# A change to a kernel

A Trainium2 kernel in raw Bass. Each change is traced through the code before it is run; then its result is given, and at the end why.

## The inputs

From the reference program:

~~~python
kernel_name = 'mk_prb_d2_jaxref_r8_5f08c1'
~~~

The reference program's inputs, by name, type and shape:

~~~text
L0_attn_x: float32 [1, 2048, 256]
L0_attn_Wqk: float32 [256, 256]
L0_attn_bqk: float32 [256]
L0_attn_Wv: float32 [256, 256]
L0_attn_bv: float32 [256]
L0_attn_Wu: float32 [256, 256]
L0_attn_bu: float32 [256]
L0_attn_Wo: float32 [256, 256]
L0_attn_bo: float32 [256]
L0_attn_ln_g: float32 [256]
L0_attn_ln_b: float32 [256]
L0_ffn_router_weight: float32 [8, 256]
L0_ffn_sh_gate: float32 [1024, 256]
L0_ffn_sh_up: float32 [1024, 256]
L0_ffn_sh_down: float32 [256, 1024]
L0_ffn_r_gate: float32 [128, 256]
L0_ffn_r_up: float32 [128, 256]
L0_ffn_r_down: float32 [256, 128]
L1_attn_W_q: float32 [256, 256]
L1_attn_W_dkv: float32 [64, 256]
L1_attn_W_uk: float32 [256, 64]
L1_attn_W_uv: float32 [256, 64]
L1_attn_W_o_w: float32 [256, 256]
L1_attn_W_o_b: float32 [256]
L1_ffn_gate_w: float32 [704, 256]
L1_ffn_up_w: float32 [704, 256]
L1_ffn_down_w: float32 [256, 704]
L1_ffn_gate_s: float32 [704]
L1_ffn_up_s: float32 [704]
L1_ffn_down_s: float32 [256]
~~~

## The kernel

This version passes the check below. Parts that the changes do not touch are left out, as marked.

~~~python
from contextlib import ExitStack
import concourse.bass as bass
from concourse import mybir
F32 = mybir.dt.float32
F32R = mybir.dt.float32r
BF16 = mybir.dt.bfloat16
ALU = mybir.AluOpType
ACT = mybir.ActivationFunctionType
AX_X = mybir.AxisListType.X
P = 128
T = 2048
D = 256
HEADS = 16
DH = D // HEADS
BLK = 512
NB = T // BLK
TPB = BLK // P
KD = D // P
INTER = 1024
MS = INTER // P
M0 = MS + 1
NR = 8
LAT = 64
M1 = 6
EPS = 1e-5
PAIRS = HEADS // 2
STACK = 3 * DH
QK_SCALE = 1.0 / DH ** 0.5
HI, LO = 0, 1
PASSES = ((HI, HI), (HI, LO), (LO, HI))
NEG = -1e30
RIGHT = "right"
LEADS, LAG = (8, 10, 12, 16), 3
STAGED = 16 * 6
NSTK = 4
RAW1 = KD * 512 + KD * 264 + KD * D + 2 * KD * M0 * P + M0 * D
RAW2 = KD * D + KD * 2 * LAT + 2 * D + 2 * KD * M1 * P + M1 * D + KD * D
def tally(plan, signals):
    count, table = {}, {}
    for step in plan:
        for name, n in signals[step[0]]:
            count[name] = count.get(name, 0) + n
            table[name, step] = count[name]
    return table
def stage1_plan():
    plan = [("ln", 0), ("w", 0), ("w", 1), ("T", 0, 0), ("T", 0, 1), ("wp", 2), ("proj", 0), ("w", 3), ("proj", 1),
            ("proj", 2), ("w", 4), ("proj", 3), ("w", 5), ("xb", 0)]
    for b in range(NB):
        for i in range(TPB):
            if b:
                plan.append(("proj", TPB * b + i))
            plan += [("ffn", b, 2 * i), ("ffn", b, 2 * i + 1)]
            if i == 1 and b + 1 < NB:
                plan += [("ln", b + 1), ("xb", b + 1)]
        if b + 1 < NB:
            plan += [("T", b + 1, 0), ("ffn", b, MS), ("comb", b), ("kv", b), ("T", b + 1, 1)]
            plan += [("down", TPB * b + i) for i in range(TPB)]
    b = NB - 1
    plan.remove(("ffn", b, 2 * TPB - 1))
    plan += [("kv", b), ("ffn", b, 2 * TPB - 1), ("kvx",), ("qT", 0, 0), ("ffn", b, MS), ("comb", b), ("qT", 0, 1)]
    plan += [("out", 0, 0), ("out", 0, 1)] + [("down", TPB * b + i) for i in range(3)]
    plan += [("oT", 0, 0), ("down", T // P - 1), ("oT", 0, 1), ("wo", 0, 0), ("wo", 0, 1), ("ln2", 0), ("into2",)]
    return plan
SIGNALS1 = {
    "into2": [("ones_set", 2), ("vv_set", 2)], "into3": [("slot_zero", 5)], "spare": [("slot_zero", 5)],
    "w": [("w_hi", 1), ("w_lo", 1)],
    "wp": [("w_hi", 1), ("wp_lo", 1)],
    "ln": [("stats", TPB), ("aggr", TPB), ("vareps", 1), ("rstd", 1), ("ln_done", TPB)],
    "xb": [("xb_done", 1)],
    "T": [("T_done", 1), ("T_hi", 1), ("T_lo", 1)],
    "proj": [("proj_done", 1), ("z_done", 2), ("top_done", 1), ("zrelu", 1), ("act_z", 2), ("q_done", 1), ("zt", 1), ("quv", 2)],
    "ffn": [("gu_done", 1), ("tanh_done", 1), ("w_done", 1), ("h_raw", 1), ("h_hi", 1), ("h_lo", 1)],
    "kv": [("kv_done", 1)],
    "comb": [("gap", 1), ("egap", 1), ("comb_step", 3)],
    "down": [("down_done", 1), ("routed", 1), ("res_done", 1)],
}
def stage2_plan():
    def chain(b):
        return {"qT": [("qT", b, 0)], "qT'": [("qT", b, 1)], "out": [("out", b, 0)], "out'": [("out", b, 1)],
                "oT": [("oT", b, 0)], "oT'": [("oT", b, 1)], "wo": [("wo", b, 0)],
                "wo'": [("wo", b, 1), ("ln2", b), ("xb2", b)], "xT": [("xT", b, 0)], "xT'": [("xT", b, 1)]}
    plan = [("xb2", 0), ("xT", 0, 0), ("w2", 0), ("xT", 0, 1), ("w2", 1), ("w2", 2), ("w2", 3), ("w2s",), ("w2p", 5), ("w2", 4)]
    for b in range(NB):
        nxt = chain(b + 1) if b + 1 < NB else dict.fromkeys(chain(0), [])
        plan += [("q", b, 0)] + nxt["qT"]
        if b == 0:
            plan += [("w2d",), ("w2", 6), ("w2p", 7)]
        plan += [("f1", b, 0), ("q", b, 1), ("st", b, 0)] + nxt["qT'"]
        plan += [("f1", b, 1), ("c", b)] + nxt["out"] + nxt["out'"]
        if b == NB - 1:
            plan += [("spare",), ("ld", 0, 0), ("ld", 0, 1)]
        plan += [("f1", b, 2), ("v", b, 0), ("f1", b, 3), ("k", b, 0)] + nxt["oT"] + [("f1", b, 4), ("k", b, 1)]
        plan += [("st", b, 1)] + nxt["oT'"] + [("f1", b, 5)] + nxt["wo"] + nxt["wo'"] + [("v", b, 1), ("d1", b, 0)]
        plan += nxt["xT"] + [("d1", b, 1)] + nxt["xT'"]
    return plan
# ... lines 96 to 117 left out
def stage3_plan():
    steps = [(j, p) for j in range(NB) for p in range(PAIRS)]
    maxima, ends, begins, turn = [], [], [], []
    for n, s in enumerate(steps):
        begins.append(len(maxima))
        if n < NSTK:
            maxima.append(("ld", *s))
        for n, unit in enumerate((i, c, e) for i in range(TPB) for c in range(s[0] + 1) for e in range(2)):
            maxima.append(("mx", *s, *unit))
            if n == 3:
                maxima += turn
        turn = [("mt", *s)]
        maxima.append(("mr", *s))
        ends.append(len(maxima) + 6)
    maxima += turn
    plan, done, products, extras = [], 0, [], []
    for n, s in enumerate(steps):
        count = TPB * (s[0] + 1)
        for kt in range(count):
            after = ends[n + 1] - ends[n] if n + 1 < len(steps) else 0
            goal = min(len(maxima), ends[n] + LEADS[s[0]] + kt * after // count)
            if n + NSTK < len(steps):
                goal = min(goal, begins[n + NSTK])
            goal = max(done, goal)
            half = max((done + goal) // 2, min(goal, ends[n]))
            plan += maxima[done:half]
            plan.append(("sxd" if kt >= TPB * s[0] else "sx", *s, kt))
            if kt == count - 1 and n + NSTK < len(steps):
                plan.append(("ld", *steps[n + NSTK]))
            plan += maxima[half:goal]
            done = goal
            products.append(("pv", *s, kt))
            if len(products) > LAG:
                step = products.pop(0)
                plan.append(step)
                if step[3] == TPB * (step[1] + 1) - 1:
                    plan.append(("cx", *step[1:3]))
                    extras.append(("ct", *step[1:3]))
                    if step[2] == PAIRS - 1:
                        extras += [(kind, step[1], i) for i in range(TPB) for kind in ("fa", "fb")]
                elif extras:
                    plan.append(extras.pop(0))
    plan += products + extras
    plan += [("cx", *steps[-1]), ("ct", *steps[-1])] + [(k, NB - 1, i) for i in range(TPB) for k in ("fa", "fb")]
    return plan
def whole_plan():
    plan2, plan3 = stage2_plan(), stage3_plan()
    loads = [s for s in plan3 if s[0] == "ld" and s[1] == 0 and s[2] < NSTK]
    first = ("sxd", 0, 0, 0)
    plan3 = [s for s in plan3 if s not in loads and s != first]
    cut = plan3.index(("mx", 0, 2, 0, 0, 0))
    head, plan3 = plan3[:cut], plan3[cut:]
    b = NB - 1
    take = lambda n: [head.pop(0) for _ in range(min(n, len(head)))]
    plan = []
    for s in plan2:
        if s == ("d1", b, 1):
            plan.append(first)
        plan.append(s)
        if s in (("f1", b, 3), ("k", b, 0), ("f1", b, 4), ("k", b, 1), ("f1", b, 5)):
            plan += take(4)
        if s == ("v", b, 1):
            plan += take(len(head))
    return stage1_plan() + plan + [("into3",)] + loads[2:] + plan3
SIGNALS3 = {
    "ld": [],
    "mx": [("mx_done", 1), ("mx_red", 1)],
    "mr": [("m_all", 1)],
    "mt": [("m_turned", 1), ("m_neg", 1)],
    "sx": [("s_done", 1), ("p_exp", 1)],
    "sxd": [("s_done", 1), ("p_exp", 1), ("p_masked", 1)],
    "pv": [("pv_done", 1)],
    "cx": [("cx_out", 1)],
    "ct": [("cx_turned", 1), ("cx_rden", 1), ("cx_norm", 2)],
    "fa": [("fin_turned", 1), ("fin_hi", 1), ("fin_lo", 1)],
    "fb": [("fin_done", 1), ("fin_sum", 1)],
}
def build(nc, A, out):
    plan3 = stage3_plan()
    plan = whole_plan()
    at = tally(plan, {**SIGNALS1, **SIGNALS2, **SIGNALS3})
    def before(step, kinds, n=1):
        where = plan.index(step) if step else len(plan)
        for s in reversed(plan[:where]):
            if s[0] in kinds:
                n -= 1
                if n == 0:
                    return s
        return None
    ctx = ExitStack()
    with ctx:
        def sb(name, shape, dt=F32, scope=ctx, side=None):
            return scope.enter_context(nc.sbuf_tensor(name, shape, dt, side=side))
        x = sb("x_res", [P, T // P, D])
        ident = sb("ident", [P, P])
# ... lines 213 to 251 left out
        s23 = ExitStack()
        vv = sb("vv", [P, T // P, HEADS, 32], F32, s23)
        wo1 = sb("wo1", [P, 2, KD, D], F32R, s23)
# ... lines 255 to 276 left out
        s2.close()
        s12.close()
        early = ExitStack()
        ks01 = sb("ks01", [P, 2, T], F32R, early, RIGHT)
        qs02 = sb("qs02", [P, 3, 2, BLK], F32R, early, RIGHT)
        cmask = sb("cmask", [P, BLK], F32, early, RIGHT)
        junk = sb("junk", [P, 2, BLK], BF16, early, RIGHT)
        mT = sb("mT", [2 * TPB, 2, P], F32R, early, RIGHT)
        mxp = sb("mxp", [P, 2, 2 * TPB, NB], F32, early, RIGHT)
        mall = sb("mall", [P, 2, 2 * TPB], F32, early, RIGHT)
        pr = sb("pr", [P, 4, 2, BLK], F32, early, RIGHT)
        ks23 = sb("ks23", [P, 2, T], F32R, s23)
        qs3 = sb("qs3", [P, 2, BLK], F32R, s23)
        ks = [ks01[:, 0, :], ks01[:, 1, :], ks23[:, 0, :], ks23[:, 1, :]]
        qs = [qs02[:, 0], qs02[:, 1], qs02[:, 2], qs3[:]]
        cxT = sb("cxT", [P, 2, 2 * P], F32, s23)
        rden = sb("rden", [P, 2, 2, 4], F32, s23)
        cx = sb("cx", [P, 2, TPB, D], F32, s23)
        fT = sb("fT", [P, 2, KD, P], F32R, s23)
        yo = sb("yo", [P, 2, D], F32, s23)
        s23.close()
        early.close()
        bank = [ctx.enter_context(nc.psum_tensor(f"bank{i}", [P, 512], F32)) for i in range(4)]
        pairA = ctx.enter_context(nc.psum_tensor("pairA", [P, 2, 512], F32))
        pairB = ctx.enter_context(nc.psum_tensor("pairB", [P, 2, 512], F32))
        gu = [pairA, pairB]
        scr_q = nc.dram_tensor("scr_q", [HEADS, STACK + 1, T], F32, kind="Internal").ap()
        scr_k = nc.dram_tensor("scr_k", [HEADS, STACK + 1, T], F32, kind="Internal").ap()
        names = {n for sig in (SIGNALS1, SIGNALS2, SIGNALS3) for v in sig.values() for n, _ in v}
        names |= {"x_first", "x_rest", "z_bias_in", "qv_in", "gate_up_in", "down_in", "const_in", "mhalf_set",
                  "small2_in", "large2_in", "vec2_in", "ones_set", "ones_stored", "vv_set", "cmask_in", "ident_in", "slot_zero"}
        names |= {f"staged{b}{which}" for b in range(NB) for which in range(2)}
        names |= {f"stack_in{i}" for i in range(NSTK)} | {f"{n}{i}" for n in ("m_row", "fin_stored") for i in range(2)}
        S = {n: ctx.enter_context(nc.semaphore(n)) for n in sorted(names)}
        def wait(eng, name, step):
            eng.wait_ge(S[name], at[name, step])
        def wait_stacks(eng, j, p):
            s = j * PAIRS + p
            eng.wait_ge(S[f"stack_in{s % NSTK}"], 64 * (s // NSTK + 1))
        def wait_row(eng, s):
            eng.wait_ge(S[f"m_row{s % 2}"], 32 * (s // 2 + 1))
        def last(kind):
            return before(None, (kind,))
        def stage1_over(eng):
            for name, kinds in (("down_done", "down"), ("kv_done", "kv"), ("res_done", "down"), ("h_hi", "ffn"),
                                ("h_lo", "ffn"), ("act_z", "proj"), ("quv", "proj"), ("q_done", "proj"), ("egap", "comb")):
                wait(eng, name, last(kinds))
        def stage2_over(eng):
            for name, kinds in (("nat_done", "d1"), ("nat_free", "d1"), ("col_lo", "k"), ("T2_hi", "xT"), ("T2_lo", "xT"),
                                ("h2_hi", "f1"), ("h2_lo", "f1"), ("o_gate", "out")):
                wait(eng, name, last(kinds))
            for which in range(2):
                eng.wait_ge(S[f"staged{NB - 1}{which}"], STAGED)
        def product(pe, out, lhsT, rhs, n, start=True, stop=True):
            steps = [(k, a, b) for k in range(n) for a, b in PASSES]
            for i, (k, a, b) in enumerate(steps):
                mm = pe.matmul(out, lhsT(a, k), rhs(b, k), start=start and i == 0, stop=stop and i == len(steps) - 1)
            return mm
        def tiles(i, w=P):
            return slice(i * w, (i + 1) * w)
        def landing(raw, shapes):
            at, views = 0, []
            for k, n in shapes:
                views.append(raw[:, at:at + k * n].rearrange("p (k n) -> p k n", k=k))
                at += k * n
            return views
        split1 = [wqv, wur, wg, wup, wdn, wo0]
        raw1v = landing(raw1, [(t.shape[2], t.shape[3]) for t in split1])
        scale1 = [1.0, 1.0, 1.0, 1.0, 0.5, 1.0]
        source1 = ["w_qv", "w_ur", "w_gate", "w_up", "w_down", "w_o"]
        arrived1 = [("qv_in", 32)] * 2 + [("gate_up_in", 32)] * 2 + [("down_in", 32)] * 2
        split2 = [wq1, wc1, wk1, wv1, wg1, wu1, wd1, wo1]
        raw2v = landing(raw2, [(KD, D), (KD, 2 * LAT), (1, D), (1, D), (KD, M1 * P), (KD, M1 * P), (M1, D), (KD, D)])
        arrived2 = [("small2_in", 64)] * 4 + [("large2_in", 64)] * 4
        source2 = ["w_q1", "w_c1", "w_k1", "w_v1", "w_gate1", "w_up1", "w_down1", "w_o1"]
        def halves2(i):
            if i in (2, 3):
                return raw2v[i][0:LAT, 0, :], split2[i][:, HI, :], split2[i][:, LO, :]
            return raw2v[i], split2[i][:, HI], split2[i][:, LO]
        bank_kv, bank_T, bank_n = bank[0], bank[1], bank[2:4]
        shared_free = {"T": "T_lo", "qT": "T2_lo", "oT": "T2_lo", "xT": "T2_lo",
                       "mt": "m_neg", "ct": "cx_norm", "fa": "fin_lo", "fb": "fin_sum"}
        nat_free = {"proj": "z_done", "down": "res_done", "out": "nat_free", "wo": "nat_free", "v": "nat_free",
                    "d1": "nat_free", "mx": "mx_red"}
        turn_of = {"down": "down_done", "mx": "mx_done"}
        def nat_bank(step):
            return None if step[0] == "proj" else (at[turn_of.get(step[0], "nat_done"), step] - 1) % 2
        nat_users = {}
        holder = [None, None]
        for s in plan:
            if s[0] in nat_free:
                mine = (0, 1) if nat_bank(s) is None else (nat_bank(s),)
                nat_users[s] = [h for i, h in enumerate(holder) if i in mine and h]
                for i in mine:
                    holder[i] = s
        def wait_nat(pe, step):
            for user in nat_users[step]:
                wait(pe, nat_free[user[0]], user)
        def wait_shared(pe, step):
            prev = before(step, tuple(shared_free))
            if prev:
                wait(pe, shared_free[prev[0]], prev)
        block = ctx.enter_context(nc.Block())
        @block.sync
        def _(sp):
# ... lines 382 to 408 left out
            for step in plan:
# ... lines 410 to 417 left out
                elif step[0] == "ld":
# ... lines 419 to 426 left out
                        sp.dma_start(cmask[:], A["causal"]).then_inc(S["cmask_in"], 16)
                    if s < NSTK:
                        sp.wait_ge(S["slot_zero"], (2, 4, 6, 10)[s])
                    else:
                        jj, pp = divmod(s - NSTK, PAIRS)
                        wait(sp, "s_done", ("sxd", jj, pp, TPB * (jj + 1) - 1))
                    for e in range(2):
                        sp.dma_start(ks[s % NSTK][64 * e:64 * e + STACK + 1, 0:(j + 1) * BLK].bitcast(F32),
                                     scr_k[2 * p + e, :, 0:(j + 1) * BLK]).then_inc(S[f"stack_in{s % NSTK}"], 16)
                        sp.dma_start(qs[s % NSTK][64 * e:64 * e + STACK + 1, e, :].bitcast(F32),
                                     scr_q[2 * p + e, :, tiles(j, BLK)]).then_inc(S[f"stack_in{s % NSTK}"], 16)
                elif step[0] == "mt":
                    _, j, p = step
                    s = j * PAIRS + p
                    wait(sp, "m_neg", step)
                    for e in range(2):
                        sp.dma_start(qs[s % NSTK][64 * e + STACK:64 * e + STACK + 1, e, :].bitcast(F32),
                                     mT[TPB * e:TPB * (e + 1), s % 2, :].bitcast(F32)).then_inc(S[f"m_row{s % 2}"], 16)
                elif step[0] == "fb":
                    _, j, i = step
                    wait(sp, "fin_sum", step)
                    sp.dma_start(out_v[:, TPB * j + i, :], yo[:, i % 2, :]).then_inc(S[f"fin_stored{i % 2}"], 16)
            for parity in range(2):
                sp.wait_ge(S[f"fin_stored{parity}"], 16 * (T // P // 2))
        @block.tensor
        def _(pe):
            def turn(psum, src, i):
                return pe.transpose(psum, src, ident[:])
            pe.wait_ge(S["ident_in"], 16)
            scores = 0
            for step in plan:
                kind = step[0]
                if kind == "into2":
                    stage1_over(pe)
                elif kind == "into3":
                    stage2_over(pe)
                    wait(pe, "w2p_lo", ("w2p", 7))
# ... lines 464 to 470 left out
                elif kind == "proj":
# ... lines 472 to 478 left out
                    product(pe, bank_n[0][:], lhs, lambda a, k: wqv[:, a, k, :], KD)
                    product(pe, bank_n[1][:, 0:264], lhs, lambda a, k: wur[:, a, k, :], KD).then_inc(S["proj_done"], 1)
                elif kind == "ffn":
                    _, b, m = step
# ... lines 483 to 486 left out
                    if f >= 2:
                        wait(pe, "h_raw", ("ffn", *divmod(f - 2, M0)))
                    rhs = lambda a, k: xT1[:, a, k, :]
                    product(pe, gu[f % 2][:, 0, :], lambda a, k: wg[:, a, k, tiles(m)], rhs, KD)
                    product(pe, gu[f % 2][:, 1, :], lambda a, k: wup[:, a, k, tiles(m)], rhs, KD).then_inc(S["gu_done"], 1)
                elif kind == "kv":
                    b = step[1]
                    for i in range(TPB):
                        n = TPB * b + i
                        wait(pe, "quv", ("proj", n))
                        wait(pe, "q_done", ("proj", n))
                        for hf in range(2):
                            mm = pe.matmul(bank_kv[:, tiles(hf)], qn[:, n, tiles(hf)], vn[:, b % 2, i, tiles(hf)],
                                           start=(n == 0 and hf == 0), stop=(n == T // P - 1), skip_group_check=True)
                    mm.then_inc(S["kv_done"], 1)
                elif kind == "down":
                    n = step[1]
                    b, i = divmod(n, TPB)
                    wait(pe, "h_lo", ("ffn", b, MS))
                    wait_nat(pe, step)
                    if n == 0:
# ... lines 508 to 510 left out
                    product(pe, o[:, D:], lambda a, m: hT1[:, a, MS, tiles(i)], lambda a, m: wdn[:, a, MS, :], 1)\
                        .then_inc(S["down_done"], 1)
                elif kind in ("qT", "oT", "xT"):
                    _, b, k = step
# ... lines 515 to 520 left out
                        src = qn[:, TPB * b + i, tiles(k)] if kind == "qT" else on[:, i, tiles(k)]
                        mm = turn(bank_T[:, tiles(i)], src, i)
                    mm.then_inc(S["T2_done"], 1)
                elif kind in ("out", "wo", "v", "d1"):
# ... lines 525 to 527 left out
                    if kind == "out":
                        wait(pe, "kv_lo", ("kvx",))
                        wait(pe, "T2_lo", ("qT", b, 1))
                    if kind == "wo":
                        wait(pe, "T2_lo", ("oT", b, 1))
# ... lines 533 to 555 left out
                elif kind in ("q", "c", "k"):
                    b = step[1]
                    prev = before(step, ("q", "c", "k"))
                    if prev:
                        wait(pe, "col_lo", prev)
                    else:
                        wait(pe, "kv_raw", ("kvx",))
                    rhs = lambda a, k: xT2[:, a, k, :]
                    if kind == "q":
# ... lines 565 to 588 left out
                elif kind == "mx":
# ... lines 590 to 594 left out
                    pe.matmul(bank_n[nat_bank(step)][:, 0:w], qs[slot][:, e, tiles(i)], ks[slot][:, c * BLK:c * BLK + w],
                              start=True, stop=True).then_inc(S["mx_done"], 1)
                elif kind == "mt":
                    _, j, p = step
# ... lines 599 to 616 left out
                elif kind == "pv":
# ... lines 618 to 620 left out
                    off = max(0, kt - TPB * j) * P
                    wait(pe, "p_masked" if own[0] == "sxd" else "p_exp", own)
                    if kt == 0 and (j or p):
                        wait(pe, "cx_out", before(step, ("cx",)))
                    elif kt == 0:
                        wait(pe, "col_lo", last("k"))
                        wait(pe, "nat_free", last("v"))
                    todo = [(e, hf) for hf in range(2) for e in range(2) if off < (hf + 1) * 2 * P]
                    for e, hf in todo:
                        lo = max(off, hf * 2 * P)
                        c = 2 * e + hf
                        mm = pe.matmul(bank[0][32 * c:32 * c + 32, lo - hf * 2 * P:2 * P], vv[:, kt, 2 * p + e, :],
                                       pr[:, g % 4, e, lo:(hf + 1) * 2 * P], start=(kt == 0),
                                       stop=(kt == TPB * j + 2 * hf + 1))
                    mm.then_inc(S["pv_done"], 1)
                elif kind == "ct":
                    _, j, p = step
                    wait(pe, "cx_out", ("cx", j, p))
                    wait_shared(pe, step)
                    for t in range(2):
                        mm = pe.transpose(bank[1][:, tiles(t)], cxT[:, p % 2, tiles(t)], ident[:])
                    mm.then_inc(S["cx_turned"], 1)
                elif kind == "fa":
                    _, j, i = step
                    wait(pe, "cx_norm", ("ct", j, PAIRS - 1))
                    wait_shared(pe, step)
                    for k in range(KD):
                        mm = pe.transpose(bank[1][:, tiles(k)], cx[:, j % 2, i, tiles(k)], ident[:])
                    mm.then_inc(S["fin_turned"], 1)
                elif kind == "fb":
                    _, j, i = step
                    wait(pe, "fin_lo", ("fa", j, i))
                    wait_shared(pe, step)
                    product(pe, bank[1][:, 0:D], lambda a, k: fT[:, a, k, :], lambda a, k: wo1[:, a, k, :], KD)\
                        .then_inc(S["fin_done"], 1)
        @block.scalar
        def _(act):
            for step in plan:
                kind = step[0]
                if kind == "into2":
                    stage1_over(act)
                elif kind == "into3":
                    stage2_over(act)
                elif kind in ("w", "wp"):
                    i = step[1]
                    act.wait_ge(S[arrived1[i][0]], arrived1[i][1])
                    act.activation(split1[i][:, HI], raw1v[i], ACT.Copy, scale=scale1[i]).then_inc(S["w_hi"], 1)
                elif kind == "T":
                    _, b, k = step
                    wait(act, "T_done", step)
                    if b:
                        wait(act, "gu_done", ("ffn", b - 1, MS))
                    act.activation(xT1[:, HI, k, :], bank_T[:], ACT.Copy).then_inc(S["T_hi"], 1)
                elif kind == "proj":
                    n = step[1]
                    wait(act, "z_done", step)
                    if n >= 2:
                        wait(act, "quv", ("proj", n - 2))
                        wait(act, "q_done", ("proj", n - 2))
                    act.activation(ez[:, n % 2, :], z[:, n % 2, 0:D], ACT.Exp).then_inc(S["act_z"], 1)
                    act.activation(tz[:, n % 2, :], z[:, n % 2, D:3 * D], ACT.Tanh, scale=0.5).then_inc(S["act_z"], 1)
                elif kind == "ffn":
# ... lines 683 to 685 left out
                    if f >= 2:
                        wait(act, "h_raw", ("ffn", *divmod(f - 2, M0)))
                    act.activation(tg1[:, f % 2, :], gu[f % 2][:, 0, :], ACT.Tanh, scale=0.5).then_inc(S["tanh_done"], 1)
                    wait(act, "h_raw", step)
# ... lines 690 to 692 left out
                    if b:
                        wait(act, "down_done", ("down", TPB * b - 1))
                    act.activation(hT1[:, HI, m, :], hr1[:, f % 2, :], ACT.Copy).then_inc(S["h_hi"], 1)
                elif kind == "comb":
                    b = step[1]
                    wait(act, "gap", step)
                    act.activation(gate[:, 1, tiles(b, TPB)], gate[:, 0, tiles(b, TPB)], ACT.Exp).then_inc(S["egap"], 1)
                elif kind in ("w2", "w2p"):
                    raw, hi, lo = halves2(step[1])
                    act.wait_ge(S[arrived2[step[1]][0]], arrived2[step[1]][1])
                    if step[1] == 6:
                        wait(act, "down_scaled", ("w2d",))
                    act.activation(hi, raw, ACT.Copy).then_inc(S["w2_hi"], 1)
                elif kind == "kvx":
                    wait(act, "kv_raw", step)
                    act.activation(kvb[:, HI], kvr[:], ACT.Copy).then_inc(S["kv_hi"], 1)
                elif kind in ("qT", "oT", "xT"):
                    _, b, k = step
                    wait(act, "T2_done", step)
                    if kind == "qT" and b == 0:
                        wait(act, "proj_done", last("proj"))
                    to = xT2 if kind == "xT" else qT2
                    act.activation(to[:, HI, k, :], bank_T[:], ACT.Copy).then_inc(S["T2_hi"], 1)
                elif kind in ("q", "k"):
                    _, b, hf = step
                    wait(act, "col_done", step)
                    prev = before(step, ("st",))
                    if prev:
                        act.wait_ge(S["staged{}{}".format(*prev[1:])], STAGED)
                    elif hf == 0:
                        wait(act, "w2_lo", ("w2", 4))
                    act.activation(qks[:, HI, hf, :], bank[0][:], ACT.Copy).then_inc(S["col_hi"], 1)
                elif kind == "c":
                    wait(act, "col_done", step)
                    act.activation(cT[0:LAT, HI, :], bank[0][0:LAT, :], ACT.Copy).then_inc(S["col_hi"], 1)
                elif kind == "f1":
                    _, b, m = step
# ... lines 730 to 741 left out
                    if b:
                        wait(act, "nat_done", ("d1", b - 1, 1))
                    act.activation(hT2[:, HI, m, :], hr2[:, f % 2, :], ACT.Copy).then_inc(S["h2_hi"], 1)
                elif kind == "mt":
                    _, j, p = step
                    s = j * PAIRS + p
                    if s == 0:
                        wait(act, "nat_free", last("out"))
                    wait(act, "m_turned", step)
                    if s >= 2:
# ... lines 752 to 754 left out
                elif kind in ("sx", "sxd"):
# ... lines 756 to 758 left out
                    wait(act, "s_done", step)
                    if g == 0:
                        wait(act, "nat_free", last("wo"))
                        wait(act, "nat_done", last("wo"))
                    if g >= 4:
                        act.wait_ge(S["pv_done"], g - 3)
                    act.activation(pr[:, g % 4, :, off:], gu[g % 2][:, :, off:], ACT.Exp, scale=QK_SCALE)\
                        .then_inc(S["p_exp"], 1)
                elif kind == "cx":
                    _, j, p = step
                    wait(act, "pv_done", ("pv", j, p, TPB * (j + 1) - 1))
                    s = j * PAIRS + p
                    if s >= 2:
                        wait(act, "cx_turned", ("ct", *divmod(s - 2, PAIRS)))
                    act.activation(cxT[:, p % 2, :], bank[0][:, 0:2 * P], ACT.Copy).then_inc(S["cx_out"], 1)
                elif kind == "fa":
                    _, j, i = step
                    wait(act, "fin_turned", step)
                    prev = before(step, ("fb",))
                    if prev:
                        wait(act, "fin_done", prev)
                    act.activation(fT[:, HI], bank[1][:, 0:D].rearrange("p (k t) -> p k t", k=KD), ACT.Copy)\
                        .then_inc(S["fin_hi"], 1)
        @block.vector
        def _(dve):
            def normalise(which, source, to, count, sems, waits):
                stats, aggr, eps, rs, done = sems
                for i in range(count):
                    dve.bn_stats(stat[:, which, i, :], source(i)).then_inc(S[stats], 1)
                dve.wait_ge(S[stats], waits[stats])
                for i in range(count):
                    dve.bn_aggr(mvar[:, which, i, :], stat[:, which, i, :]).then_inc(S[aggr], 1)
                dve.wait_ge(S[aggr], waits[aggr])
                dve.tensor_scalar(veps[:, which, 0:count], mvar[:, which, 0:count, 1], EPS, None, ALU.add)\
                    .then_inc(S[eps], 1)
                dve.wait_ge(S[rs], waits[rs])
                for i in range(count):
                    dve.tensor_scalar(to(i), source(i), mvar[:, which, i, 0:1], rstd[:, which, i:i + 1],
                                      ALU.subtract, ALU.mult).then_inc(S[done[i]], 1)
            def normalise_gain(source, to, gain, bias, count, sems, waits):
# ... lines 799 to 804 left out
                dve.wait_ge(S[aggr], waits[aggr])
                dve.tensor_scalar(veps[:, 1, 0:count], mvar[:, 1, 0:count, 1], EPS, None, ALU.add).then_inc(S[eps], 1)
                for i in range(count):
                    dve.scalar_tensor_tensor(to(i), source(i), mvar[:, 1, i, 0:1], gain, ALU.subtract, ALU.mult)\
# ... lines 809 to 812 left out
                for i in range(count):
                    dve.scalar_tensor_tensor(to(i), to(i), rstd[:, 1, i:i + 1], bias, ALU.mult, ALU.add)\
                        .then_inc(S[done], 1)
            def low(out, raw, hi, sem, scale=1.0):
                if scale == 1.0:
                    dve.tensor_tensor(out, raw, hi, ALU.subtract).then_inc(S[sem], 1)
                else:
                    dve.scalar_tensor_tensor(out, raw, scale, hi, ALU.mult, ALU.subtract).then_inc(S[sem], 1)
            for step in plan:
# ... lines 822 to 845 left out
                elif kind == "proj":
# ... lines 847 to 850 left out
                    if n >= 2:
                        wait(dve, "quv", ("proj", n - 2))
                        wait(dve, "q_done", ("proj", n - 2))
                    dve.tensor_tensor(z[:, n % 2, 0:512], bank_n[0][:], bias_z[:, 0:512], ALU.add).then_inc(S["z_done"], 1)
                    dve.tensor_tensor(z[:, n % 2, 512:776], bank_n[1][:, 0:264], bias_z[:, 512:776], ALU.add)\
                        .then_inc(S["z_done"], 1)
# ... lines 857 to 864 left out
                elif kind == "ffn":
# ... lines 866 to 868 left out
                    dve.scalar_tensor_tensor(tg1[:, f % 2, :], tg1[:, f % 2, :], 1.0, gu[f % 2][:, 0, :],
                                             ALU.add, ALU.mult).then_inc(S["w_done"], 1)
                    if f >= 2:
                        wait(dve, "h_lo", ("ffn", *divmod(f - 2, M0)))
                    wait(dve, "w_done", step)
                    dve.tensor_tensor(hr1[:, f % 2, :], gu[f % 2][:, 1, :], tg1[:, f % 2, :], ALU.mult)\
                        .then_inc(S["h_raw"], 1)
                elif kind == "comb":
                    b = step[1]
                    sl = tiles(b, TPB)
                    wait(dve, "top_done", ("proj", TPB * b + TPB - 1))
                    dve.tensor_tensor(gate[:, 0, sl], top[:, sl, 1], top[:, sl, 0], ALU.subtract).then_inc(S["gap"], 1)
                    wait(dve, "egap", step)
                    c0 = at["comb_step", step] - 3
                    dve.tensor_scalar(gate[:, 2, sl], gate[:, 1, sl], 1.0, None, ALU.add).then_inc(S["comb_step"], 1)
                    dve.wait_ge(S["comb_step"], c0 + 1)
                    dve.reciprocal(gate[:, 2, sl], gate[:, 2, sl]).then_inc(S["comb_step"], 1)
# ... lines 886 to 931 left out
                elif kind == "out":
# ... lines 933 to 936 left out
                    if prev:
                        wait(dve, "nat_free", prev)
                    wait(dve, *(("T2_done", ("xT", b - 1, 1)) if b else ("T_done", last("T"))))
                    wait(dve, "ln_halved", ("kvx",))
                    normalise_gain(lambda t: o[:, tiles(t, D)], lambda t: on[:, 2 * pair + t, :], lng[:], lnb[:], 2,
                                   ("o_stats", "o_aggr", "o_eps", "o_rstd", ["o_centred", "nat_free"], "o_norm"),
                                   {n: at[n, step] for n in ("o_stats", "o_aggr", "o_rstd", "o_centred", "nat_free")})
                elif kind == "wo" or kind == "d1":
# ... lines 945 to 947 left out
                    wait(dve, "nat_done", step)
                    wait(dve, *(("xb2_done", ("xb2", b)) if kind == "d1" else ("res_done", ("down", TPB * b + TPB - 1))))
                    dve.tensor_tensor(x[:, n:n + 2, :], o[:].rearrange("p (t d) -> p t d", t=2), x[:, n:n + 2, :], ALU.add)\
                        .then_inc(S["nat_free"], 1)
                elif kind == "ln2":
                    b = step[1]
                    wait(dve, "nat_free", ("wo", b, 1))
                    wait(dve, "T2_done", ("oT", b, 1))
                    if b:
# ... lines 957 to 967 left out
                elif kind == "v":
# ... lines 969 to 973 left out
                    dve.tensor_copy(vv[:, n:n + 2, :, 0:DH], o[:].rearrange("p (t h d) -> p t h d", t=2, h=HEADS))\
                        .then_inc(S["nat_free"], 1)
                elif kind == "f1":
                    _, b, m = step
                    f = b * M1 + m
                    wait(dve, "tanh2_done", step)
                    dve.scalar_tensor_tensor(tg2[:, f % 2, :], tg2[:, f % 2, :], 1.0, gu[f % 2][:, 0, :],
                                             ALU.add, ALU.mult).then_inc(S["w2_done"], 1)
                    if f >= 2:
                        wait(dve, "h2_lo", ("f1", *divmod(f - 2, M1)))
# ... lines 984 to 986 left out
                elif kind == "mx":
# ... lines 988 to 990 left out
                    if units == 0:
                        dve.wait_ge(S["cmask_in"], 16)
                        wait(dve, "o_gate", last("out"))
                    wait(dve, "mx_done", step)
                    to = mxp[:, (j * PAIRS + p) % 2, TPB * e + i, c:c + 1]
                    if c < j:
                        dve.tensor_reduce(to, scores[:], AX_X, ALU.max).then_inc(S["mx_red"], 1)
                    else:
                        w = (i + 1) * P
                        if units >= 2:
                            dve.wait_ge(S["mx_red"], units - 1)
                        dve.tensor_tensor_reduce(junk[:, units % 2, 0:w], scores[:, 0:w], cmask[:, BLK - w:], 1.0, 0.0,
                                                 ALU.add, ALU.max, to).then_inc(S["mx_red"], 1)
                elif kind == "mr":
                    _, j, p = step
                    s = j * PAIRS + p
                    wait(dve, "mx_red", ("mx", j, p, TPB - 1, j, 1))
                    if s >= 2:
                        wait(dve, "m_turned", ("mt", *divmod(s - 2, PAIRS)))
                    dve.tensor_reduce(mall[:, s % 2, :], mxp[:, s % 2, :, 0:j + 1], AX_X, ALU.max).then_inc(S["m_all"], 1)
                elif kind == "ct":
                    _, j, p = step
                    wait(dve, "cx_turned", step)
                    turned = bank[1][:, 0:2 * P].rearrange("p (t e h w) -> p t e h w", t=2, e=2, h=2)
                    den = bank[1][:, 0:2 * P].rearrange("p (t c w) -> p t c w", t=2, c=4)[:, :, :, DH]
                    prev = before(step, ("ct",))
                    if prev:
                        wait(dve, "cx_norm", prev)
                    if j >= 2:
                        wait(dve, "fin_turned", ("fa", j - 2, TPB - 1))
                    dve.reciprocal(rden[:, p % 2, :, :], den).then_inc(S["cx_rden"], 1)
                    wait(dve, "cx_rden", step)
                    for t in range(2):
                        to = cx[:, j % 2].rearrange("p (h t) (g d) -> p t g h d", t=2, d=DH)[:, t, 2 * p:2 * p + 2]
                        scale = rden[:, p % 2, t, :].rearrange("p (e h) -> p e h", e=2).unsqueeze(3)\
                            .broadcast_to([P, 2, 2, DH])
                        dve.tensor_tensor(to, turned[:, t, :, :, 0:DH], scale, ALU.mult).then_inc(S["cx_norm"], 1)
                elif kind == "fa":
                    wait(dve, "fin_hi", step)
                    low(fT[:, LO], bank[1][:, 0:D].rearrange("p (k t) -> p k t", k=KD), fT[:, HI], "fin_lo")
                elif kind == "fb":
                    _, j, i = step
                    n = TPB * j + i
                    wait(dve, "fin_done", step)
                    if n >= 2:
                        dve.wait_ge(S[f"fin_stored{i % 2}"], 16 * (n // 2))
                    dve.tensor_tensor(yo[:, i % 2, :], bank[1][:, 0:D], x[:, n, :], ALU.add).then_inc(S["fin_sum"], 1)
        @block.gpsimd
        def _(pool):
            pool.memset(mhalf[:], -0.5).then_inc(S["mhalf_set"], 1)
            pool.wait_ge(S["mhalf_set"], 1)
            def power(which, count, sem_in, value, sem_out):
                pool.wait_ge(S[sem_in], value)
                pool.tensor_tensor(rstd[:, which, 0:count], veps[:, which, 0:count], mhalf[:, 0:count], ALU.pow)\
                    .then_inc(S[sem_out], 1)
            for step in plan:
                kind = step[0]
                if kind == "into2":
                    stage1_over(pool)
                    pool.memset(ones_row[:, 0], 0.0).then_inc(S["ones_set"], 1)
                    pool.memset(ones_row[:, 1], 1.0).then_inc(S["ones_set"], 1)
                    pool.memset(vv[:, :, :, DH + 1:], 0.0).then_inc(S["vv_set"], 1)
                    pool.memset(vv[:, :, :, DH], 1.0).then_inc(S["vv_set"], 1)
                elif kind == "spare":
                    wait(pool, "T2_done", ("qT", NB - 1, 1))
                    wait(pool, "o_gate", last("out"))
                    for slot in range(2):
# ... lines 1058 to 1082 left out
                elif kind == "proj":
                    n = step[1]
                    b, i = divmod(n, TPB)
                    if b >= 2:
                        wait(pool, "kv_done", ("kv", b - 2))
                    wait(pool, "act_z", step)
                    pool.tensor_tensor(tz[:, n % 2, :], tz[:, n % 2, :], z[:, n % 2, D:3 * D], ALU.mult)\
# ... lines 1090 to 1105 left out
                elif kind == "out":
                    _, b, pair = step
                    prev = before(step, ("out",))
                    if prev:
                        wait(pool, "nat_free", prev)
                    power(1, 2, "o_eps", at["o_eps", step], "o_rstd")
                    if pair == 0:
                        wait(pool, "quv", ("proj", TPB * b + TPB - 1))
                    wait(pool, "o_norm", step)
                    sl = slice(2 * pair, 2 * pair + 2)
# ... lines 1116 to 1143 left out
def kernel(**inputs):
# ... lines 1145 to 1148 left out
    def padded(w, axis):
        pad = [(0, 0)] * w.ndim
        pad[axis] = (0, M1 * P - w.shape[axis])
        return np.pad(w, pad)
# ... lines 1153 to 1185 left out
    for name, value in laid.items():
        value = np.ascontiguousarray(value)
        arrays[f"in_{name}"] = value
        aps[name] = nc.dram_tensor(f"in_{name}", value.shape, mybir.dt.from_np(value.dtype), kind="ExternalInput").ap()
    out = nc.dram_tensor("out_y", (T, D), F32, kind="ExternalOutput").ap()
# ... lines 1191 to 1194 left out
~~~

## The check

Each version is built for the chip and then run in the instruction-level simulator with its race detector on. The run must end, and the outputs must be finite and agree with the reference within bounds. A version can fail by a data race, a semaphore race, a deadlock, NaN or inf, wrong values, a read of memory that it has not written, or a refusal by the build. The simulator fills memory that was never written with NaN and refuses most reads of bytes that still belong to an earlier tile. The race detector takes semaphore waits and drains, with what follows from them, as order. Queue order serves between TensorE's matmuls and transposes, except in the row-tile case below; on another engine it does not order a compute instruction's write after an earlier compute instruction's read, whatever the distance. It also counts as data races, when nothing orders them, two engines on one PSUM bank and 32-partition quadrant, reads included; two matmuls from different row tiles of one tiling mode into one bank and quadrant; and two Pool instructions in which different Q7 cores both read or both write the same 16 partitions, the cores being counted from each operand's start partition. A wait on an engine's compute instruction covers its earlier compute instructions. Most reads of SBUF or PSUM bytes last written under another tensor's name are refused, padding included.

## Change 1, to the kernel above

~~~diff
--- before.py
+++ after.py
@@ -47,17 +47,18 @@
             ("proj", 2), ("w", 4), ("proj", 3), ("w", 5), ("xb", 0)]
     for b in range(NB):
         for i in range(TPB):
-            if b:
+            if b and i:
                 plan.append(("proj", TPB * b + i))
             plan += [("ffn", b, 2 * i), ("ffn", b, 2 * i + 1)]
             if i == 1 and b + 1 < NB:
                 plan += [("ln", b + 1), ("xb", b + 1)]
         if b + 1 < NB:
             plan += [("T", b + 1, 0), ("ffn", b, MS), ("comb", b), ("kv", b), ("T", b + 1, 1)]
+            plan += [("proj", TPB * (b + 1))]
             plan += [("down", TPB * b + i) for i in range(TPB)]
     b = NB - 1
     plan.remove(("ffn", b, 2 * TPB - 1))
-    plan += [("kv", b), ("ffn", b, 2 * TPB - 1), ("kvx",), ("qT", 0, 0), ("ffn", b, MS), ("comb", b), ("qT", 0, 1)]
+    plan += [("kv", b), ("qT", 0, 0), ("ffn", b, 2 * TPB - 1), ("kvx",), ("qT", 0, 1), ("ffn", b, MS), ("comb", b)]
     plan += [("out", 0, 0), ("out", 0, 1)] + [("down", TPB * b + i) for i in range(3)]
     plan += [("oT", 0, 0), ("down", T // P - 1), ("oT", 0, 1), ("wo", 0, 0), ("wo", 0, 1), ("ln2", 0), ("into2",)]
     return plan
@@ -158,13 +159,15 @@
                 elif extras:
                     plan.append(extras.pop(0))
     plan += products + extras
-    plan += [("cx", *steps[-1]), ("ct", *steps[-1])] + [(k, NB - 1, i) for i in range(TPB) for k in ("fa", "fb")]
+    plan += [("cx", *steps[-1]), ("ct", *steps[-1]), ("fa", NB - 1, 0)]
+    for i in range(TPB):
+        plan += [("fa", NB - 1, i + 1)] * (i + 1 < TPB) + [("fz", NB - 1, i)]
     return plan
 def whole_plan():
     plan2, plan3 = stage2_plan(), stage3_plan()
     loads = [s for s in plan3 if s[0] == "ld" and s[1] == 0 and s[2] < NSTK]
-    first = ("sxd", 0, 0, 0)
-    plan3 = [s for s in plan3 if s not in loads and s != first]
+    first = [("sxd", 0, 0, kt) for kt in range(TPB)]
+    plan3 = [s for s in plan3 if s not in loads + first]
     cut = plan3.index(("mx", 0, 2, 0, 0, 0))
     head, plan3 = plan3[:cut], plan3[cut:]
     b = NB - 1
@@ -172,13 +175,13 @@
     plan = []
     for s in plan2:
         if s == ("d1", b, 1):
-            plan.append(first)
+            plan.append(first[0])
         plan.append(s)
         if s in (("f1", b, 3), ("k", b, 0), ("f1", b, 4), ("k", b, 1), ("f1", b, 5)):
             plan += take(4)
         if s == ("v", b, 1):
             plan += take(len(head))
-    return stage1_plan() + plan + [("into3",)] + loads[2:] + plan3
+    return stage1_plan() + plan + [("into3",)] + loads[2:] + first[1:] + plan3
 SIGNALS3 = {
     "ld": [],
     "mx": [("mx_done", 1), ("mx_red", 1)],
@@ -191,6 +194,7 @@
     "ct": [("cx_turned", 1), ("cx_rden", 1), ("cx_norm", 2)],
     "fa": [("fin_turned", 1), ("fin_hi", 1), ("fin_lo", 1)],
     "fb": [("fin_done", 1), ("fin_sum", 1)],
+    "fz": [("fin_done", 1), ("fin_sum", 1)],
 }
 def build(nc, A, out):
     plan3 = stage3_plan()
@@ -292,7 +296,7 @@
         cxT = sb("cxT", [P, 2, 2 * P], F32, s23)
         rden = sb("rden", [P, 2, 2, 4], F32, s23)
         cx = sb("cx", [P, 2, TPB, D], F32, s23)
-        fT = sb("fT", [P, 2, KD, P], F32R, s23)
+        fT = sb("fT", [P, 2, 2, KD, P], F32R, s23)
         yo = sb("yo", [P, 2, D], F32, s23)
         s23.close()
         early.close()
@@ -357,8 +361,8 @@
         shared_free = {"T": "T_lo", "qT": "T2_lo", "oT": "T2_lo", "xT": "T2_lo",
                        "mt": "m_neg", "ct": "cx_norm", "fa": "fin_lo", "fb": "fin_sum"}
         nat_free = {"proj": "z_done", "down": "res_done", "out": "nat_free", "wo": "nat_free", "v": "nat_free",
-                    "d1": "nat_free", "mx": "mx_red"}
-        turn_of = {"down": "down_done", "mx": "mx_done"}
+                    "d1": "nat_free", "mx": "mx_red", "fz": "fin_sum"}
+        turn_of = {"down": "down_done", "mx": "mx_done", "fz": "fin_done"}
         def nat_bank(step):
             return None if step[0] == "proj" else (at[turn_of.get(step[0], "nat_done"), step] - 1) % 2
         nat_users = {}
@@ -442,7 +446,7 @@
                     for e in range(2):
                         sp.dma_start(qs[s % NSTK][64 * e + STACK:64 * e + STACK + 1, e, :].bitcast(F32),
                                      mT[TPB * e:TPB * (e + 1), s % 2, :].bitcast(F32)).then_inc(S[f"m_row{s % 2}"], 16)
-                elif step[0] == "fb":
+                elif step[0] in ("fb", "fz"):
                     _, j, i = step
                     wait(sp, "fin_sum", step)
                     sp.dma_start(out_v[:, TPB * j + i, :], yo[:, i % 2, :]).then_inc(S[f"fin_stored{i % 2}"], 16)
@@ -647,11 +651,15 @@
                     for k in range(KD):
                         mm = pe.transpose(bank[1][:, tiles(k)], cx[:, j % 2, i, tiles(k)], ident[:])
                     mm.then_inc(S["fin_turned"], 1)
-                elif kind == "fb":
+                elif kind in ("fb", "fz"):
                     _, j, i = step
                     wait(pe, "fin_lo", ("fa", j, i))
-                    wait_shared(pe, step)
-                    product(pe, bank[1][:, 0:D], lambda a, k: fT[:, a, k, :], lambda a, k: wo1[:, a, k, :], KD)\
+                    if kind == "fb":
+                        wait_shared(pe, step)
+                    else:
+                        wait_nat(pe, step)
+                    o = bank[1] if kind == "fb" else bank_n[nat_bank(step)]
+                    product(pe, o[:, 0:D], lambda a, k: fT[:, i % 2, a, k, :], lambda a, k: wo1[:, a, k, :], KD)\
                         .then_inc(S["fin_done"], 1)
         @block.scalar
         def _(act):
@@ -774,10 +782,10 @@
                 elif kind == "fa":
                     _, j, i = step
                     wait(act, "fin_turned", step)
-                    prev = before(step, ("fb",))
+                    prev = before(step, ("fb", "fz")) if i < 2 else ("fb" if j < NB - 1 else "fz", j, i - 2)
                     if prev:
                         wait(act, "fin_done", prev)
-                    act.activation(fT[:, HI], bank[1][:, 0:D].rearrange("p (k t) -> p k t", k=KD), ACT.Copy)\
+                    act.activation(fT[:, i % 2, HI], bank[1][:, 0:D].rearrange("p (k t) -> p k t", k=KD), ACT.Copy)\
                         .then_inc(S["fin_hi"], 1)
         @block.vector
         def _(dve):
@@ -1027,14 +1035,15 @@
                         dve.tensor_tensor(to, turned[:, t, :, :, 0:DH], scale, ALU.mult).then_inc(S["cx_norm"], 1)
                 elif kind == "fa":
                     wait(dve, "fin_hi", step)
-                    low(fT[:, LO], bank[1][:, 0:D].rearrange("p (k t) -> p k t", k=KD), fT[:, HI], "fin_lo")
-                elif kind == "fb":
+                    low(fT[:, i % 2, LO], bank[1][:, 0:D].rearrange("p (k t) -> p k t", k=KD), fT[:, i % 2, HI], "fin_lo")
+                elif kind in ("fb", "fz"):
                     _, j, i = step
                     n = TPB * j + i
                     wait(dve, "fin_done", step)
                     if n >= 2:
                         dve.wait_ge(S[f"fin_stored{i % 2}"], 16 * (n // 2))
-                    dve.tensor_tensor(yo[:, i % 2, :], bank[1][:, 0:D], x[:, n, :], ALU.add).then_inc(S["fin_sum"], 1)
+                    o = bank[1] if kind == "fb" else bank_n[nat_bank(step)]
+                    dve.tensor_tensor(yo[:, i % 2, :], o[:, 0:D], x[:, n, :], ALU.add).then_inc(S["fin_sum"], 1)
         @block.gpsimd
         def _(pool):
             pool.memset(mhalf[:], -0.5).then_inc(S["mhalf_set"], 1)
~~~

### Trace

1. The hunks in order:
 - `stage1_plan`: for each b ≥ 1 the first `proj` moves ahead of the previous block's `down` steps (bank_n, z, xT1). `qT` 0 and 1 move around `kvx` (bank_T, bank_kv).
 - `stage3_plan`: the last block's `fb` becomes `fz`, with each `fa` one ahead.
 - `whole_plan`: `sxd(0,0,1..3)` move to just after `into3` and `loads[2:]` (pr, pairA/pairB).
 - `SIGNALS3`: `fz` raises fin_done and fin_sum.
 - `fT` goes from [P,2,KD,P] to [P,2,2,KD,P], 2048 to 4096 bytes a partition.
 - `nat_free` and `turn_of` gain `fz` (bank_n).
 - SP stores after `fz` too.
 - PE `fb`/`fz` read `fT[:, i % 2, ...]`; `fz` writes bank_n.
 - ACT `fa` writes `fT[:, i % 2, HI]` with a changed wait.
 - DVE `fa` uses `fT[:, i % 2, LO]` and HI; DVE `fb`/`fz` read bank[1] or bank_n.

2. The moved `proj`. For n = 4 it now stands after `T(1,1)`, so xT1 of block 1 is requested before it. It takes both bank_n banks; `nat_users` is computed from the new plan, so `wait_nat` gives it the previous holders, and the first two downs get z_done of proj 4. On DVE `wait(dve, "quv", ("proj", n - 2))` looks back to proj 2, long issued. On Pool, b = 1 needs no kv wait, and for n = 8 `kv_done` of kv 0 is earlier in the plan. No cycle appears.

3. `qT(0,0)` before `kvx`. ACT keeps `wait(act, "proj_done", last("proj"))`, and all projs precede it. PE lines 515 to 520 are left out; bank_T uses are chained by `before(step, shared_free)`, which follows the new order. `out` still waits kv_lo and T2_lo. `comb(3)` still precedes `out(0,0)`. Nothing printed breaks here; the left-out lines are not judged.

4. `sxd(0,0,1..3)` early. These are g = 1, 2, 3, so ACT's `if g >= 4` does not fire and pr slots 1 to 3 are distinct. The m row of step 0 comes from `mt(0,0)`, which is in `head`, placed after `v(3,1)` and before `first[0]`. Thus its row load is ahead in every queue. pv steps keep their order, so `g - 3` still counts the right pv. PE's score branch is left out; no printed line contradicts it.

5. `fz` on PE. fin_done counts 12 fb first, so fz 0..3 have counts 13..16 and `nat_bank` gives 0, 1, 0, 1. `fz` 0's user on bank 0 is the last mx there (mx_red), and `fz` 2's is `fz` 0 (fin_sum). `fa(3,1)` finds `fa(3,0)` as its previous shared user and waits fin_lo. DVE adds from the same `nat_bank`. The operands are PSUM plus SBUF into SBUF, one PSUM input, which is legal.

6. ACT's reuse of fT. For i ≥ 2, `("fb" if j < NB - 1 else "fz", j, i - 2)` is the last reader of that parity. For `fa(3,1)` the plan gives `fb(2,3)`, also parity 1. For `fa(j,0)` the wait on `fb(j-1,3)` covers `fb(j-1,2)` on the same engine. `fa(3,2)` waits fz 0, which stands before it. These HI writes are ordered.

7. DVE `fa`. Which i does it use? The branch reads:
 `elif kind == "fa":` / `wait(dve, "fin_hi", step)` / `low(fT[:, i % 2, LO], ..., fT[:, i % 2, HI], "fin_lo")`.
 There is no `_, j, i = step` in it; PE's and ACT's `fa` branches both have one. Python takes the function's leftover i, set by whichever earlier step unpacked one: `fb`/`fz`, or `mx`, whose `to = mxp[:, ..., TPB * e + i, c:c + 1]` needs its i. `ct` binds j, p and t only. The loop variables in `normalise` are local to it.

8. The first `fa` by hand. With LAG 3, `pv(0,7,3)` is popped at sx kt = 2 of step 8 (j = 1, p = 0), giving cx(0,7) and filling extras with ct, fa 0, fb 0 and so on. kt = 3 pops `ct(0,7)`, and kt = 4 pops `fa(0,0)`.
 The maxima before it: at step 8, count = 8, each j = 1 step has 16 mx, one mt and one mr, so after = 18. The goal is ends[8] + 10 + 4·18//8 = ends[8] + 19, and ends[8] is 6 past mr of step 8: 25 entries past it. The cap begins[12] lies 54 past, so it does not bind.
 Of those 25, 18 are step 9 (16 mx, mt, mr); the next seven are step 10's mx 0 to 3, mt, mx 4, mx 5. Units run (i, c, e) with four per i, so mx 5 has i = 1. All these mx steps precede `pv` and `fa(0,0)` at kt = 4, and no `fb` has run. DVE's i is 1.

9. What follows. For `fa(0,0)` ACT writes `fT[:, 0, HI]`. DVE, after fin_hi, reads `fT[:, 1, HI]`. Its only writer is ACT in an `fa` with odd i, the first being `fa(0,1)`, which stands later and must wait fin_done of `fb(0,0)`. So no write under the name fT exists there. `fb(0,0)` would then read `fT[:, 0, LO]`, equally unwritten, since DVE's LO went to slot 1.
 The bytes of fT are allocated after `s2.close()` and `s12.close()`, where earlier stages' tensors probably lay, so they either belong to an earlier tensor or were never written. The first is refused as a read; the second is a read of memory that it has not written.

10. Is it a race instead? At that point no fT slot 1 write is in flight: ACT's next `fa` waits for `fb(0,0)`, which waits fin_lo. So the access is ordered and simply wrong. A later instance would be finite: `fa(3,0)` with a leftover 3 computes the LO of the other slot.

11. Space: fT grows by 2 KiB, and the total cannot be formed from the printed lines.

12. Weighing: the stale i in DVE's `fa` is certain on every schedule, since i is fixed when the program is written out, and it is met at the first `fa`. The expected first failure is a read of fT bytes that fT never wrote. The plan moves close on the printed lines.

Verdict before the run: it reads memory that it has not written, or goes out of bounds (chance of passing: 3 in 100).

### Result

The version read memory that it had not written, or went out of bounds.

~~~text
RuntimeError: Attempt to read data for sbuf tensor fT (id: 76) accessed memory that's potentially conflicting with
  - wu1 (line 214, 
~~~

## Trying a fix

Steps 7 to 9 found it: the message's refused read is of fT, id 76, by DVE's `fa`, whose `fT[:, i % 2, HI]` takes a leftover i. The conflicting wu1 (line 214) is an earlier tensor; the list is cut there. That branch must unpack its own step, as PE's and ACT's do.

~~~diff
--- before.py
+++ after.py
@@ -1035,4 +1035,5 @@
                         dve.tensor_tensor(to, turned[:, t, :, :, 0:DH], scale, ALU.mult).then_inc(S["cx_norm"], 1)
                 elif kind == "fa":
+                    _, j, i = step
                     wait(dve, "fin_hi", step)
                     low(fT[:, i % 2, LO], bank[1][:, 0:D].rearrange("p (k t) -> p k t", k=KD), fT[:, i % 2, HI], "fin_lo")
~~~

With its own i, DVE reads the HI slot that ACT has just written and fills the LO slot that PE reads. ACT's `fin_done` wait, passed on by `fin_hi`, also orders the LO reuse. The other printed fT users already unpack i. The run got past allocation, so space is settled. What remains is a fault in the plan moves, which touch left-out branches: the early `sxd` steps, `qT` before `kvx`, or the final `fz` banks. Chance of passing: 84 in 100.

The patched version passed the check.

The pass confirms that unpacking `step` in DVE's `fa` cures the fault: the instruction now uses the slot that ACT wrote and PE reads. It adds no wait and gives up no part of the change. The plan moves, the `fz` banks and the space passed together in the check, and no hunk was tested alone; the patched version was not run on a chip.

## Why change 1 failed

The deciding rule, refusal of bytes last written under another tensor's name, comes from the check. The message does not name the instruction; DVE's read of the HI slot is likely the one, since PE's read of the equally unwritten LO slot waits for `fin_lo`.

In the kernel before the change `fT[:, HI]` had no slot index, so the branch needed no `i`.

A chip would be harmed too, by the code: `fb(0,0)` would multiply a low part that was never computed. That is not run.

The trace in hindsight. The verdict before the run was right. Steps 7 to 9 decided it, and a recount of step 8 agrees.

Step 4 is false in "placed after `v(3,1)`". The head holds 19 steps (8 mx, mr, 4 mx, mt, 4 mx, mr); the five `take(4)` empty it, and `mt(0,0)`, the 14th, follows `("k", 3, 1)`. It still precedes `first[0]`.

Step 9 left open whether the bytes of fT belong to an earlier tensor or were never written; the message names an earlier tensor, wu1. Steps 3 and 4 leave PE lines unjudged; the patched version, with the same plan moves, passed with them in that check.

To carry over. When a change adds an index such as `i % 2` to a buffer used by several engine blocks, check that each engine's branch binds that index from its own step; a Python name left over from an earlier branch can pick another slot without any error from Python.
